# A change to a kernel

A Trainium2 kernel in Tile. Each change is traced through the code before it is run; then its result is given, and at the end why.

## The inputs

The reference program's inputs, by name, type and shape:

~~~text
x: float32 [4, 256, 256]
ctx_1024: float32 [4, 4096, 256]
L0_xattn_Wq: float32 [256, 256]
L0_xattn_bq: float32 [256]
L0_xattn_Wk: float32 [256, 256]
L0_xattn_bk: float32 [256]
L0_xattn_Wv: float32 [256, 256]
L0_xattn_bv: float32 [256]
L0_xattn_Wh: float32 [256, 256]
L0_xattn_bh: float32 [256]
L0_attn_Wqkv: float32 [256, 768]
L0_attn_bqkv: float32 [768]
L0_attn_Wout: float32 [256, 256]
L0_attn_bout: float32 [256]
L0_attn_omega: float32 [2, 16, 16, 32]
L0_attn_quad_nodes: float32 [2]
L0_attn_quad_weights: float32 [2]
L0_ffn_w_gate: int32 [768, 256]
L0_ffn_w_up: int32 [768, 256]
L0_ffn_w_down: int32 [256, 768]
~~~

## The kernel

This version passes the check below.

~~~python
import itertools
from contextlib import ExitStack
import numpy as np
import concourse.bass as bass
import concourse.tile as tile
from concourse import mybir
from concourse._compat import with_exitstack
from concourse.masks import make_identity
F32 = mybir.dt.float32
AF = mybir.ActivationFunctionType
ALU = mybir.AluOpType
AX = mybir.AxisListType
PSUM = bass.MemoryType.PSUM
ET = mybir.EngineType
P = 128
B, T, D = 4, 256, 256
S = 4096
H, HD = 16, 16
KC = D // P
NT = B * T // P
NQ = H // 4
CH = 512
NCH = S // CH
KT = CH // P
VW = H * (HD + 1) + 16
VP = 8 * (HD + 1) + 16
R, M = 2, 32
HID = 768
NH = HID // P
LN_EPS = 1e-5
@with_exitstack
def perceiver_layer(
    ctx: ExitStack, tc: tile.TileContext,
    x, ctxT, wqP, bqP, wkP, bkP, wvP, bvP, whT, bh,
    wqkv, bqkv, wout, bout, omega, nodes, weights, w_gate, w_up, w_down,
    out,
):
    nc = tc.nc
    const = ctx.enter_context(tc.tile_pool(name="const", bufs=1))
    def load(src, shape, name, dtype=F32, queue=None, pool=const):
        t = pool.tile(shape, dtype, tag=name, name=name)
        (queue or nc.scalar).dma_start(out=t, in_=src)
        return t
    xr = const.tile([P, NT, D], F32, tag="xr", name="xr")
    for t in range(NT):
        nc.scalar.dma_start(out=xr[:, t, :], in_=x[t * P : (t + 1) * P, :])
    wq_sb = load(wqP, [P, KC, NQ * P], "wq_sb")
    bq_sb = load(bqP, [P, NQ], "bq_sb")
    bk_sb = const.tile([P, KC], F32, tag="bk_sb", name="bk_sb")
    for q in range(NQ):
        for j in range(4):
            h = 4 * (q % 2) + j
            nc.gpsimd.dma_start(
                out=bk_sb[h * HD : (h + 1) * HD, q // 2 : q // 2 + 1],
                in_=bkP[32 * j + 1 : 32 * j + 1 + HD, q : q + 1],
            )
    bv_sb = load(bvP.partition_broadcast(P), [P, VW], "bv_sb")
    wh_sb = load(whT, [P, KC, D], "wh_sb")
    bh_sb = load(bh.partition_broadcast(P), [P, D], "bh_sb")
    wqkv_sb = load(wqkv, [P, KC, 3 * D], "wqkv_sb")
    bqkv_sb = load(bqkv.partition_broadcast(P), [P, 3 * D], "bqkv_sb")
    om_sb = load(omega, [P, 2, P], "om_sb")
    nod = load(nodes, [P, 1], "nod")
    wei = load(weights, [P, 1], "wei")
    wout_sb = load(wout, [P, KC, D], "wout_sb")
    bout_sb = load(bout.partition_broadcast(P), [P, D], "bout_sb")
    ident = const.tile([P, P], F32, tag="ident", name="ident")
    make_identity(nc, ident)
    eps = const.tile([P, 1], F32, tag="eps", name="eps")
    nc.gpsimd.memset(eps, LN_EPS)
    def layernorm(z, tiles, pool):
        n = len(tiles)
        mv = pool.tile([P, n, 2], F32, tag="ln_mv", name="ln_mv")
        for i, t in enumerate(tiles):
            st = pool.tile([P, 6], F32, tag="ln_st", name="ln_st")
            nc.vector.bn_stats(st, xr[:, t, :])
            nc.vector.bn_aggr(mv[:, i, :], st)
        rs = pool.tile([P, n], F32, tag="ln_rs", name="ln_rs")
        nc.scalar.activation(rs, mv[:, :, 1], AF.Sqrt, bias=eps)
        nc.vector.reciprocal(rs, rs)
        for i, t in enumerate(tiles):
            nc.vector.tensor_scalar(
                z[:, t, :], xr[:, t, :], mv[:, i, 0:1], rs[:, i : i + 1], ALU.subtract, ALU.mult
            )
    def transposed(dst, src, psum, tag):
        n = src.shape[1] // P
        ps = psum.tile([P, n, P], F32, tag=tag, name="tr")
        for k in range(n):
            nc.tensor.transpose(ps[:, k, :], src[:, k * P : (k + 1) * P], ident)
        nc.scalar.copy(dst, ps)
    cross_attention(tc, xr, ctxT, wq_sb, bq_sb, wkP, bk_sb, wvP, bv_sb, wh_sb, bh_sb,
                    ident, layernorm, transposed)
    late = ctx.enter_context(tc.tile_pool(name="late", bufs=1))
    ints = [
        load(src, shape, name, mybir.dt.int32, nc.sync, late)
        for src, shape, name in (
            (w_gate, [P, KC, HID], "wg_i"), (w_up, [P, KC, HID], "wu_i"), (w_down, [P, NH, D], "wd_i"))
    ]
    work = ctx.enter_context(tc.tile_pool(name="work", bufs=2))
    sq2s = late.tile([P, 1], F32, tag="sq2s", name="sq2s")
    nc.vector.tensor_scalar(sq2s, nod, 0.0, 2.0, ALU.max, ALU.mult)
    nc.scalar.activation(sq2s, sq2s, AF.Sqrt)
    fac = late.tile([P, 1], F32, tag="fac", name="fac")
    nc.vector.tensor_scalar(fac, wei, 0.0, 1.0 / M, ALU.max, ALU.mult)
    mask = late.tile([P, 3, P], F32, tag="mask", name="mask")
    nc.gpsimd.memset(mask, 1.0)
    for i in (0, 2):
        nc.gpsimd.affine_select(
            out=mask[:, i, :], in_=mask[:, i, :], compare_op=ALU.is_ge, fill=0.0, base=0,
            pattern=[[1, P]], channel_multiplier=-1,
        )
    z = late.tile([P, NT, D], F32, tag="z", name="z")
    zT = late.tile([P, KC, B * T], F32, tag="zT", name="zT")
    qkT = late.tile([P, 4, B * T], F32, tag="qkT", name="qkT")
    va = late.tile([P, NT, H, HD + 1], F32, tag="va", name="va")
    nc.gpsimd.memset(va[:, :, :, HD : HD + 1], 1.0)
    qk = late.tile([P, NT, 2 * D], F32, tag="qk", name="qk")
    nrm = late.tile([P, NT, 2 * H], F32, tag="nrm", name="nrm")
    att = late.tile([P, NT, D], F32, tag="att", name="att")
    with tc.tile_pool(name="ps_q", bufs=2, space=PSUM) as ps_q:
        layernorm(z, range(NT), work)
        for t in range(NT):
            ts = slice(t * P, (t + 1) * P)
            transposed(zT[:, :, ts], z[:, t, :], ps_q, "tr")
            pqk = ps_q.tile([P, 2 * D], F32, tag="pqk", name="pqk")
            pv = ps_q.tile([P, D], F32, tag="pv", name="pv")
            for ps, cols in ((pqk, slice(0, 2 * D)), (pv, slice(2 * D, 3 * D))):
                for k in range(KC):
                    nc.tensor.matmul(
                        ps, lhsT=zT[:, k, ts], rhs=wqkv_sb[:, k, cols], start=k == 0, stop=k == KC - 1
                    )
            nc.vector.tensor_tensor(qk[:, t, :], pqk, bqkv_sb[:, : 2 * D], ALU.add)
            nc.vector.tensor_tensor(
                va[:, t, :, :HD], pv.rearrange("p (h d) -> p h d", d=HD),
                bqkv_sb[:, 2 * D :].rearrange("p (h d) -> p h d", d=HD), ALU.add,
            )
            sq = work.tile([P, 2 * D], F32, tag="sq", name="sq")
            nc.gpsimd.tensor_tensor(sq, qk[:, t, :], qk[:, t, :], ALU.mult)
            nc.vector.tensor_reduce(nrm[:, t, :], sq.rearrange("p (h d) -> p h d", d=HD), AX.X, ALU.add)
        nc.scalar.activation(nrm, nrm, AF.Sqrt)
        nc.vector.tensor_scalar(nrm, nrm, 1e-12, None, ALU.max)
        nc.vector.reciprocal(nrm, nrm)
        for t in range(NT):
            qkn = work.tile([P, 2 * D], F32, tag="qkn", name="qkn")
            nc.vector.tensor_tensor(
                qkn.rearrange("p (h d) -> p h d", d=HD),
                qk[:, t, :].rearrange("p (h d) -> p h d", d=HD),
                nrm[:, t, :].unsqueeze(2).to_broadcast([P, 2 * H, HD]), ALU.mult,
            )
            transposed(qkT[:, :, t * P : (t + 1) * P], qkn, ps_q, "tr")
    with tc.tile_pool(name="ps_f", bufs=4, space=PSUM) as ps_f, \
            tc.tile_pool(name="ps_a", bufs=2, space=PSUM) as ps_a, \
            tc.tile_pool(name="ps_o", bufs=2, space=PSUM) as ps_o:
        def features(pair):
            rows = slice(32 * (pair % 4), 32 * (pair % 4) + 32)
            got = []
            for s in range(2):
                f = work.tile([P, B * T], F32, tag=f"f{s}", name=f"f{s}")
                for c in range(B * T // 512):
                    cs = slice(c * 512, (c + 1) * 512)
                    ps = ps_f.tile([P, 512], F32, tag="pf", name="pf")
                    nc.tensor.matmul(
                        ps, lhsT=om_sb[rows, pair // 4, :], rhs=qkT[rows, 2 * s + pair // 4, cs],
                        start=True, stop=True,
                    )
                    nc.vector.tensor_scalar(f[:, cs], ps, sq2s, nod, ALU.mult, ALU.subtract)
                nc.gpsimd.tensor_scalar(f, f, 20.0, -20.0, ALU.min, ALU.max)
                nc.scalar.activation(f, f, AF.Exp)
                if s == 1:
                    nc.vector.tensor_scalar(f, f, fac, None, ALU.mult)
                got.append(f)
            return got
        def attend(pair, qf, kf):
            po = ps_o.tile([P, NT, 2, HD + 1], F32, tag="po", name="po")
            for b in range(B):
                ats = []
                for j in range(2):
                    rows = slice(64 * j, 64 * j + 64)
                    t0 = b * T
                    pa = ps_a.tile([P, 3, P], F32, tag="pa", name="pa")
                    nc.tensor.matmul(
                        pa[:, 0:2, :], lhsT=kf[rows, t0 : t0 + P], rhs=qf[rows, t0 : t0 + T],
                        start=True, stop=True,
                    )
                    nc.tensor.matmul(
                        pa[:, 2, :], lhsT=kf[rows, t0 + P : t0 + T], rhs=qf[rows, t0 + P : t0 + T],
                        start=True, stop=True,
                    )
                    at = work.tile([P, 3, P], F32, tag="at", name="at", bufs=4)
                    nc.vector.tensor_tensor(at, pa, mask, ALU.mult)
                    ats.append(at)
                for j, at in enumerate(ats):
                    h = 2 * pair + j
                    nc.tensor.matmul(
                        po[:, 2 * b, j, :], lhsT=at[:, 0, :], rhs=va[:, 2 * b, h, :], start=True, stop=True
                    )
                    for i in range(2):
                        nc.tensor.matmul(
                            po[:, 2 * b + 1, j, :], lhsT=at[:, 1 + i, :], rhs=va[:, 2 * b + i, h, :],
                            start=i == 0, stop=i == 1,
                        )
            den = work.tile([P, NT, 2], F32, tag="den", name="den")
            nc.vector.tensor_scalar(den, po[:, :, :, HD], 1e-6, None, ALU.max)
            nc.vector.reciprocal(den, den)
            nc.vector.tensor_tensor(
                att[:, :, 2 * pair * HD : 2 * (pair + 1) * HD].rearrange("p t (j d) -> p t j d", d=HD),
                po[:, :, :, :HD], den.unsqueeze(3).to_broadcast([P, NT, 2, HD]), ALU.mult,
            )
        ready = features(0)
        for pair in range(H // 2):
            following = features(pair + 1) if pair + 1 < H // 2 else None
            attend(pair, *ready)
            ready = following
    wg, wu, wd = (
        late.tile(list(w.shape), F32, tag=f"w{i}", name=f"w{i}") for i, w in enumerate(ints)
    )
    for w, w_i in zip((wg, wu, wd), ints):
        nc.vector.tensor_scalar(w, w_i, 1.0 / 127.0, None, ALU.mult)
    with tc.tile_pool(name="ps_t", bufs=1, space=PSUM) as ps_t, \
            tc.tile_pool(name="ps_y", bufs=2, space=PSUM) as ps_y, \
            tc.tile_pool(name="ps_g", bufs=2, space=PSUM) as ps_g:
        for t in range(NT):
            oT = work.tile([P, KC, P], F32, tag="oT", name="oT")
            transposed(oT, att[:, t, :], ps_t, "tr")
            py = ps_y.tile([P, D], F32, tag="py", name="py")
            for k in range(KC):
                nc.tensor.matmul(py, lhsT=oT[:, k, :], rhs=wout_sb[:, k, :], start=k == 0, stop=k == KC - 1)
            y = work.tile([P, D], F32, tag="y", name="y")
            nc.vector.tensor_tensor(y, py, bout_sb, ALU.add)
            nc.gpsimd.tensor_tensor(xr[:, t, :], xr[:, t, :], y, ALU.add)
        for half in range(2):
            tiles = range(half * NT // 2, (half + 1) * NT // 2)
            layernorm(z, tiles, work)
            for t in tiles:
                transposed(zT[:, :, t * P : (t + 1) * P], z[:, t, :], ps_t, "tr")
        for half in range(2):
            tok = slice(half * 512, (half + 1) * 512)
            hT = work.tile([P, NH, 512], F32, tag="hT", name="hT")
            for n in range(NH):
                ns = slice(n * P, (n + 1) * P)
                pg = ps_g.tile([P, 512], F32, tag="pg", name="pg")
                pu = ps_g.tile([P, 512], F32, tag="pu", name="pu")
                for ps, w in ((pg, wg), (pu, wu)):
                    for k in range(KC):
                        nc.tensor.matmul(ps, lhsT=w[:, k, ns], rhs=zT[:, k, tok], start=k == 0, stop=k == KC - 1)
                sg = work.tile([P, 512], F32, tag="sg", name="sg")
                nc.scalar.activation(sg, pg, AF.Silu)
                nc.vector.tensor_tensor(hT[:, n, :], sg, pu, ALU.mult)
            for i in range(4):
                t = half * 4 + i
                pd = ps_y.tile([P, D], F32, tag="py", name="pd")
                for n in range(NH):
                    nc.tensor.matmul(
                        pd, lhsT=hT[:, n, i * P : (i + 1) * P], rhs=wd[:, n, :], start=n == 0, stop=n == NH - 1
                    )
                o = work.tile([P, D], F32, tag="o", name="o")
                nc.vector.tensor_tensor(o, pd, xr[:, t, :], ALU.add)
                nc.sync.dma_start(out=out[t * P : (t + 1) * P, :], in_=o)
def cross_attention(tc, xr, ctxT, wq_sb, bq_sb, wkP, bk_sb, wvP, bv_sb, wh_sb, bh_sb,
                    ident, layernorm, transposed):
    nc = tc.nc
    NU = B * NQ
    NR = 2 * S // (2 * P)
    LEAD = 4
    with ExitStack() as st:
        big = st.enter_context(tc.tile_pool(name="big", bufs=1))
        cpool = st.enter_context(tc.tile_pool(name="cpool", bufs=4))
        upool = st.enter_context(tc.tile_pool(name="upool", bufs=2))
        qT = big.tile([P, NQ, B * T], F32, tag="qT", name="qT")
        kts = [[big.tile([P, S], F32, tag=f"kt{i}{j}", name="kt") for j in range(2)] for i in range(2)]
        vs = [
            [big.tile([P, KT, VP], F32, tag=f"v{i}_{c}", name="v") for c in range(NCH)] for i in range(2)
        ]
        negs = [big.tile([P, 2, 4, 32], F32, tag=f"neg{i}", name="neg") for i in range(2)]
        wk_sb = big.tile([P, KC, D], F32, tag="wk_sb", name="wk_sb")
        wv_sb = big.tile([P, KC, D], F32, tag="wv_sb", name="wv_sb")
        with tc.tile_pool(name="wide", bufs=1) as wide:
            wk = wide.tile([P, KC, H, 32], F32, tag="wk", name="wk")
            nc.sync.dma_start(out=wk, in_=wkP.rearrange("p k (h r) -> p k h r", r=32))
            wv = wide.tile([P, KC, VW], F32, tag="wv", name="wv")
            nc.sync.dma_start(out=wv, in_=wvP)
            for k in range(KC):
                nc.vector.tensor_copy(
                    wk_sb[:, k, :].rearrange("p (h d) -> p h d", d=HD), wk[:, k, :, 1 : 1 + HD]
                )
                nc.vector.tensor_copy(
                    wv_sb[:, k, :].rearrange("p (h d) -> p h d", d=HD),
                    wv[:, k, : H * (HD + 1)].rearrange("p (h e) -> p h e", e=HD + 1)[:, :, :HD],
                )
        with tc.tile_pool(name="ln1", bufs=2) as ln1, tc.tile_pool(name="ps_i", bufs=2, space=PSUM) as ps_i:
            z = ln1.tile([P, NT, D], F32, tag="z1", name="z1", bufs=1)
            zT = ln1.tile([P, KC, B * T], F32, tag="zT1", name="zT1", bufs=1)
            layernorm(z, range(NT), ln1)
            for t in range(NT):
                transposed(zT[:, :, t * P : (t + 1) * P], z[:, t, :], ps_i, "tr")
            for c in range(B * T // 512):
                cs = slice(c * 512, (c + 1) * 512)
                for q in range(NQ):
                    ps = ps_i.tile([P, 512], F32, tag="pq", name="pq")
                    for k in range(KC):
                        nc.tensor.matmul(
                            ps, lhsT=wq_sb[:, k, q * P : (q + 1) * P], rhs=zT[:, k, cs],
                            start=k == 0, stop=k == KC - 1,
                        )
                    nc.vector.tensor_scalar(qT[:, q, cs], ps, bq_sb[:, q : q + 1], None, ALU.add)
        for i in range(2):
            for kt in kts[i]:
                nc.gpsimd.memset(kt, 0.0)
                for j in range(4):
                    nc.gpsimd.memset(kt[32 * j : 32 * j + 1, :], 1.0)
            for v in vs[i]:
                nc.gpsimd.memset(v, 1.0)
            nc.gpsimd.memset(negs[i], 0.0)
        small = st.enter_context(tc.tile_pool(name="small", bufs=2))
        epool = st.enter_context(tc.tile_pool(name="epool", bufs=2))
        ps_t = st.enter_context(tc.tile_pool(name="ps_t", bufs=3, space=PSUM))
        ps_m = st.enter_context(tc.tile_pool(name="ps_m", bufs=3, space=PSUM))
        ps_v = st.enter_context(tc.tile_pool(name="ps_v", bufs=1, space=PSUM))
        ps_x = st.enter_context(tc.tile_pool(name="ps_x", bufs=1, space=PSUM))
        items = [(what, p, c) for p in range(2 * B) for what in "kv" for c in range(NCH)]
        contexts = []
        loads = iter(items)
        def load_context():
            for _, p, c in itertools.islice(loads, 1):
                t = cpool.tile([P, KC, CH], F32, tag="ctx", name="ctx")
                nc.sync.dma_start(out=t, in_=ctxT[p // 2, c])
                contexts.append(t)
        def context(p, c):
            load_context()
            return contexts.pop(0)
        for _ in range(3):
            load_context()
        def key(p, c):
            m, x = p % 2, context(p, c)
            pk = ps_x.tile([P, CH], F32, tag="x", name="pk")
            for k in range(KC):
                nc.tensor.matmul(
                    pk, lhsT=wk_sb[:, k, m * P : (m + 1) * P], rhs=x[:, k, :],
                    start=k == 0, stop=k == KC - 1,
                )
            ku = upool.tile([P, CH], F32, tag="ku", name="ku")
            nc.scalar.activation(ku, pk, AF.Identity, bias=bk_sb[:, m : m + 1])
            for h in range(8):
                r0 = 32 * (h % 4) + 1
                nc.sync.dma_start(
                    out=kts[p % 2][h // 4][r0 : r0 + HD, c * CH : (c + 1) * CH],
                    in_=ku[h * HD : (h + 1) * HD, :],
                )
        def value(p, c):
            m, x = p % 2, context(p, c)
            pv = ps_x.tile([P, KT, P], F32, tag="x", name="pv")
            for i in range(KT):
                for k in range(KC):
                    nc.tensor.matmul(
                        pv[:, i, :], lhsT=x[:, k, i * P : (i + 1) * P], rhs=wv_sb[:, k, m * P : (m + 1) * P],
                        start=k == 0, stop=k == KC - 1,
                    )
            nc.scalar.copy(
                vs[p % 2][c][:, :, : 8 * (HD + 1)].rearrange("p t (h d) -> p t h d", d=HD + 1)[:, :, :, :HD],
                pv.rearrange("p t (h d) -> p t h d", d=HD),
            )
        mxs, qas, pavs, es, rows_of = {}, {}, {}, {}, {}
        def maxima(s):
            u, w = divmod(s, NR)
            b, q = divmod(u, NQ)
            c, i = divmod(w // 2, 2)
            if w == 0:
                mxs[u] = small.tile([P, 2, 4, NCH], F32, tag="mx", name="mx")
            kt, mx = kts[u // 2 % 2][u % 2], mxs[u]
            t0 = b * T + i * P
            heads = (2, 3) if w % 2 == 0 else (0, 1)
            pms = [ps_m.tile([P, CH], F32, tag="pm", name="pm") for _ in heads]
            def products():
                for j, pm in zip(heads, pms):
                    rows = slice(32 * j, 32 * j + 32)
                    nc.tensor.matmul(
                        pm, lhsT=qT[rows, q, t0 : t0 + P], rhs=kt[rows, c * CH : (c + 1) * CH],
                        start=True, stop=True,
                    )
            def reduce():
                for j, pm in zip(heads, pms):
                    nc.vector.tensor_reduce(mx[:, i, j, c : c + 1], pm, AX.X, ALU.max)
            return products, reduce
        def shift(u):
            b, q = divmod(u, NQ)
            neg = negs[u % 2]
            nc.vector.tensor_reduce(neg[:, :, :, 0], mxs.pop(u), AX.X, ALU.max, negate=True)
            def turn():
                pn = ps_x.tile([P, T], F32, tag="x", name="pn")
                for i in range(2):
                    nc.tensor.transpose(
                        pn[:, i * P : (i + 1) * P], neg[:, i].rearrange("p j r -> p (j r)"), ident
                    )
                qas[u] = small.tile([P, T], F32, tag="qa", name="qa")
                nc.vector.tensor_tensor(qas[u], pn, qT[:, q, b * T : (b + 1) * T], ALU.add)
            return turn
        def scores(r):
            u, w = divmod(r, NR)
            n, g = divmod(w, 2)
            kt, qa = kts[u // 2 % 2][u % 2], qas[u]
            pts = [ps_t.tile([P, 2, T], F32, tag="pt", name="pt") for _ in range(2)]
            def products(i):
                for j, pt in enumerate(pts):
                    rows = slice(32 * (2 * g + j), 32 * (2 * g + j) + 32)
                    ks = slice((2 * n + i) * P, (2 * n + i + 1) * P)
                    nc.tensor.matmul(pt[:, i, :], lhsT=kt[rows, ks], rhs=qa[rows, :], start=True, stop=True)
            def exps():
                for j, pt in enumerate(pts):
                    e = epool.tile([P, 2, T], F32, tag=f"e{2 * g + j}", name=f"e{2 * g + j}")
                    nc.scalar.activation(e, pt, AF.Exp, scale=0.25)
                    es[r // 2, 2 * g + j] = e
            return products, exps
        def product(n, i):
            u, w = divmod(n, NR // 2)
            q = u % NQ
            if w == 0 and i == 0:
                pavs[u] = ps_v.tile([P, T], F32, tag="pav", name="pav")
            t = 2 * w + i
            v = vs[u // 2 % 2][t // KT]
            for h in range(4):
                c0 = (4 * (q % 2) + h) * (HD + 1)
                nc.tensor.matmul(
                    pavs[u][32 * h : 32 * h + 32, :], lhsT=v[:, t % KT, c0 : c0 + 32],
                    rhs=es[n, h][:, i, :], start=t == 0, stop=t == S // P - 1,
                )
            if i == 1:
                for h in range(4):
                    del es[n, h]
        def finish(u):
            b, q = divmod(u, NQ)
            av = small.tile([P, T], F32, tag="av", name="av")
            def copy():
                nc.vector.tensor_copy(av, pavs.pop(u))
            def normalise():
                if q % 2 == 0:
                    rows_of[b] = small.tile([P, D], F32, tag="xo", name="xo")
                xo = rows_of[b]
                pt = ps_x.tile([P, 2, 4, 32], F32, tag="x", name="pt_x")
                for i in range(2):
                    nc.tensor.transpose(
                        pt[:, i].rearrange("p j r -> p (j r)"), av[:, i * P : (i + 1) * P], ident
                    )
                rd = small.tile([P, 2, 4], F32, tag="rd", name="rd")
                nc.vector.reciprocal(rd, pt[:, :, :, HD])
                on = small.tile([P, 2, 4, HD], F32, tag="on", name="on")
                nc.vector.tensor_tensor(
                    on, pt[:, :, :, :HD], rd.unsqueeze(3).to_broadcast([P, 2, 4, HD]), ALU.mult
                )
                bias = bv_sb[:, 4 * q * (HD + 1) : 4 * (q + 1) * (HD + 1)].rearrange("p (h e) -> p h e", e=HD + 1)
                for i in range(2):
                    nc.gpsimd.tensor_tensor(on[:, i], on[:, i], bias[:, :, :HD], ALU.add)
                for i in range(2):
                    for j in range(4):
                        r0 = 64 * (q % 2) + 16 * j + 8 * i
                        nc.sync.dma_start(
                            out=xo[r0 : r0 + 8, :].rearrange("a (r d) -> a r d", d=HD),
                            in_=on[:, i, j, :],
                        )
            def turn():
                oT = small.tile([P, KC, P], F32, tag="oT1", name="oT1")
                px = ps_x.tile([P, KC, P], F32, tag="x", name="px")
                for k in range(KC):
                    nc.tensor.transpose(px[:, k, :], rows_of[b][:, k * P : (k + 1) * P], ident)
                nc.vector.tensor_copy(oT, px)
                rows_of[b] = oT
            def project():
                t, oT = 2 * b + q // 2, rows_of.pop(b)
                py = ps_x.tile([P, D], F32, tag="x", name="py1")
                for k in range(KC):
                    nc.tensor.matmul(
                        py, lhsT=oT[:, k, :], rhs=wh_sb[:, k, :], start=k == 0, stop=k == KC - 1
                    )
                y = small.tile([P, D], F32, tag="y1", name="y1")
                nc.vector.tensor_tensor(y, py, bh_sb, ALU.add)
                nc.gpsimd.tensor_tensor(xr[:, t, :], xr[:, t, :], y, ALU.add)
            return [copy, normalise] + ([turn, project] if q % 2 == 1 else [])
        with tc.manual_schedule(engines={ET.PE, ET.Activation, ET.DVE, ET.SP}):
            for c in range(NCH):
                key(0, c)
            for s in range(NR + LEAD):
                products, reduce = maxima(s)
                products()
                reduce()
                if s % 4 == 1 and s < NR:
                    value(0, s // 4)
                if s == NR - 1:
                    turn = shift(0)
            turn()
            after = {}
            for r in range(NU * NR + 2):
                u, w = divmod(r, NR)
                if r < NU * NR:
                    products, exps = scores(r)
                    s = r + NR + LEAD
                    more = maxima(s) if s < NU * NR else None
                    products(0)
                    if more:
                        more[0]()
                    products(1)
                    exps()
                    if more:
                        more[1]()
                if r >= 2:
                    product(r // 2 - 1, r % 2)
                if w == 1 and u > 0:
                    pieces = finish(u - 1)
                    pieces[0]()
                    for at, piece in zip((5, 17, 21), pieces[1:]):
                        after[r + at] = piece
                if r >= NU * NR:
                    continue
                if w == NR - LEAD - 1 and u + 1 < NU:
                    after[r + 2] = shift(u + 1)
                if w % 4 == 3:
                    p = u // 2 + 1
                    if p < 2 * B:
                        (key if u % 2 == 0 else value)(p, w // 4)
                if r in after:
                    after.pop(r)()
            for r in sorted(after):
                after.pop(r)()
def _heads_apart(w, ones):
    out = np.zeros((H, 32) + w.shape[1:], w.dtype)
    out[:, 1 : 1 + HD] = w.reshape((H, HD) + w.shape[1:])
    if ones:
        out[:, 0] = 1
    return out.reshape((H * 32,) + w.shape[1:])
def _rows(w):
    return w.reshape(-1, P, w.shape[-1]).transpose(1, 0, 2)
def _laid_out(x, ctx_1024, p):
    f32 = np.float32
    wv = np.zeros((VW, D), f32)
    bv = np.zeros((VW,), f32)
    wv[: H * (HD + 1)].reshape(H, HD + 1, D)[:, :HD] = p["xattn_Wv"].reshape(H, HD, D)
    bv[: H * (HD + 1)].reshape(H, HD + 1)[:, :HD] = p["xattn_bv"].reshape(H, HD)
    bv[: H * (HD + 1)].reshape(H, HD + 1)[:, HD] = 1
    om = np.zeros((2, 4, 2, HD, 2, R, M), f32)
    by_head = p["attn_omega"].transpose(1, 2, 0, 3).reshape(2, 4, 2, HD, R, M)
    for j in range(2):
        om[:, :, j, :, j] = by_head[:, :, j]
    per_feature = lambda v: np.tile(np.repeat(v, M), 2).reshape(P, 1)
    return {
        "x": x.reshape(B * T, D),
        "ctxT": ctx_1024.reshape(B, NCH, CH, KC, P).transpose(0, 1, 4, 3, 2),
        "wqP": _rows(_heads_apart(p["xattn_Wq"], False).T),
        "bqP": _heads_apart(p["xattn_bq"], False).reshape(NQ, P).T,
        "wkP": _rows(_heads_apart(p["xattn_Wk"], False).T),
        "bkP": _heads_apart(p["xattn_bk"], True).reshape(NQ, P).T,
        "wvP": _rows(wv.T),
        "bvP": bv,
        "whT": _rows(p["xattn_Wh"].T),
        "bh": p["xattn_bh"],
        "wqkv": _rows(p["attn_Wqkv"]),
        "bqkv": p["attn_bqkv"],
        "wout": _rows(p["attn_Wout"]),
        "bout": p["attn_bout"],
        "omega": om.reshape(2, P, P).transpose(1, 0, 2),
        "nodes": per_feature(p["attn_quad_nodes"]),
        "weights": per_feature(p["attn_quad_weights"]),
        "w_gate": _rows(p["ffn_w_gate"].T),
        "w_up": _rows(p["ffn_w_up"].T),
        "w_down": _rows(p["ffn_w_down"].T),
    }
def kernel(**inputs):
    import concourse.bacc as _bacc
    from concourse.bass_utils import run_bass_kernel_spmd as _run
    params = {k[3:]: np.asarray(v) for k, v in inputs.items() if k.startswith("L0_")}
    laid_out = _laid_out(np.asarray(inputs["x"]), np.asarray(inputs["ctx_1024"]), params)
    nc = _bacc.Bacc("TRN2", target_bir_lowering=False, num_devices=1)
    arrays, args = {}, []
    for name, a in laid_out.items():
        a = np.ascontiguousarray(a)
        arrays[f"in_{name}_dram"] = a
        args.append(
            nc.dram_tensor(f"in_{name}_dram", a.shape, mybir.dt.from_np(a.dtype), kind="ExternalInput").ap()
        )
    out = nc.dram_tensor("out_0_dram", (B * T, D), F32, kind="ExternalOutput").ap()
    with tile.TileContext(nc) as tc:
        perceiver_layer(tc, *args, out)
    r = _run(nc, [arrays], core_ids=[0])
    return r.results[0]["out_0_dram"].reshape(B, T, D)
~~~

## The check

Each version is built for the chip and then run in the instruction-level simulator with its race detector on. The run must end, and the outputs must be finite and agree with the reference within bounds. A version can fail by a data race, a semaphore race, a deadlock, NaN or inf, wrong values, a read of memory that it has not written, or a refusal by the build. The simulator fills memory that was never written with NaN and refuses most reads of bytes that still belong to an earlier tile. Tile gives a tile its slot at its first write; tiles of one tag take their slots in the order in which the code first writes them, while other ready work may be reordered; a deadlock over slots is found when the kernel is built.

## Change 1, to the kernel above

~~~diff
--- before.py
+++ after.py
@@ -333,32 +333,42 @@
         def key(p, c):
             m, x = p % 2, context(p, c)
             pk = ps_x.tile([P, CH], F32, tag="x", name="pk")
-            for k in range(KC):
+            def half(k):
                 nc.tensor.matmul(
                     pk, lhsT=wk_sb[:, k, m * P : (m + 1) * P], rhs=x[:, k, :],
                     start=k == 0, stop=k == KC - 1,
                 )
-            ku = upool.tile([P, CH], F32, tag="ku", name="ku")
-            nc.scalar.activation(ku, pk, AF.Identity, bias=bk_sb[:, m : m + 1])
-            for h in range(8):
-                r0 = 32 * (h % 4) + 1
-                nc.sync.dma_start(
-                    out=kts[p % 2][h // 4][r0 : r0 + HD, c * CH : (c + 1) * CH],
-                    in_=ku[h * HD : (h + 1) * HD, :],
-                )
+            def out():
+                ku = upool.tile([P, CH], F32, tag="ku", name="ku")
+                nc.scalar.activation(ku, pk, AF.Identity, bias=bk_sb[:, m : m + 1])
+                for h in range(8):
+                    r0 = 32 * (h % 4) + 1
+                    nc.sync.dma_start(
+                        out=kts[p % 2][h // 4][r0 : r0 + HD, c * CH : (c + 1) * CH],
+                        in_=ku[h * HD : (h + 1) * HD, :],
+                    )
+            return half, out
         def value(p, c):
             m, x = p % 2, context(p, c)
             pv = ps_x.tile([P, KT, P], F32, tag="x", name="pv")
-            for i in range(KT):
-                for k in range(KC):
-                    nc.tensor.matmul(
-                        pv[:, i, :], lhsT=x[:, k, i * P : (i + 1) * P], rhs=wv_sb[:, k, m * P : (m + 1) * P],
-                        start=k == 0, stop=k == KC - 1,
-                    )
-            nc.scalar.copy(
-                vs[p % 2][c][:, :, : 8 * (HD + 1)].rearrange("p t (h d) -> p t h d", d=HD + 1)[:, :, :, :HD],
-                pv.rearrange("p t (h d) -> p t h d", d=HD),
-            )
+            def half(part):
+                for i in range(2 * part, 2 * part + 2):
+                    for k in range(KC):
+                        nc.tensor.matmul(
+                            pv[:, i, :], lhsT=x[:, k, i * P : (i + 1) * P],
+                            rhs=wv_sb[:, k, m * P : (m + 1) * P], start=k == 0, stop=k == KC - 1,
+                        )
+            def out():
+                nc.scalar.copy(
+                    vs[p % 2][c][:, :, : 8 * (HD + 1)].rearrange("p t (h d) -> p t h d", d=HD + 1)[:, :, :, :HD],
+                    pv.rearrange("p t (h d) -> p t h d", d=HD),
+                )
+            return half, out
+        def whole(item):
+            half, out = item
+            half(0)
+            half(1)
+            out()
         mxs, qas, pavs, es, rows_of = {}, {}, {}, {}, {}
         def maxima(s):
             u, w = divmod(s, NR)
@@ -476,13 +486,13 @@
             return [copy, normalise] + ([turn, project] if q % 2 == 1 else [])
         with tc.manual_schedule(engines={ET.PE, ET.Activation, ET.DVE, ET.SP}):
             for c in range(NCH):
-                key(0, c)
+                whole(key(0, c))
             for s in range(NR + LEAD):
                 products, reduce = maxima(s)
                 products()
                 reduce()
                 if s % 4 == 1 and s < NR:
-                    value(0, s // 4)
+                    whole(value(0, s // 4))
                 if s == NR - 1:
                     turn = shift(0)
             turn()
@@ -500,21 +510,23 @@
                     exps()
                     if more:
                         more[1]()
-                if r >= 2:
-                    product(r // 2 - 1, r % 2)
-                if w == 1 and u > 0:
-                    pieces = finish(u - 1)
-                    pieces[0]()
-                    for at, piece in zip((5, 17, 21), pieces[1:]):
-                        after[r + at] = piece
-                if r >= NU * NR:
-                    continue
-                if w == NR - LEAD - 1 and u + 1 < NU:
-                    after[r + 2] = shift(u + 1)
-                if w % 4 == 3:
-                    p = u // 2 + 1
-                    if p < 2 * B:
-                        (key if u % 2 == 0 else value)(p, w // 4)
+                if r % 2 == 1:
+                    if r >= 3:
+                        product(r // 2 - 1, 0)
+                        product(r // 2 - 1, 1)
+                    if w == 1 and u > 0:
+                        pieces = finish(u - 1)
+                        pieces[0]()
+                        for at, piece in zip((6, 18, 22), pieces[1:]):
+                            after[r + at] = piece
+                    if w == NR - LEAD - 1 and u + 1 < NU:
+                        after[r + 2] = shift(u + 1)
+                elif r < NU * NR and u // 2 + 1 < 2 * B:
+                    if w % 4 == 0:
+                        item = (key if u % 2 == 0 else value)(u // 2 + 1, w // 4)
+                    item[0](w % 4 // 2)
+                    if w % 4 == 2:
+                        item[1]()
                 if r in after:
                     after.pop(r)()
             for r in sorted(after):
~~~

### Trace

1. The diff, hunk by hunk.
 - `key` and `value` no longer emit their work. They take the context tile, make `pk` or `pv` (pool `ps_x`, tag `x`, `bufs=1`) and return `half, out`.
 - `whole` calls `half(0)`, `half(1)`, `out()` for the prologue.
 - The prologue calls go through `whole`.
 - The main loop does both `product` calls on odd r, moves the finish pieces to offsets (6, 18, 22), keeps `shift` at `w == NR - LEAD - 1` with `after[r + 2]`, and spreads each key or value item over w % 4 == 0 and w % 4 == 2.

2. Constants: NCH = 8, KT = 4, KC = 2, NU = 16, NR = 2*4096/256 = 32, LEAD = 4. The main loop runs r = 0..513.

3. Are the halves complete? `key.half(0)` has k = 0 with start, `half(1)` has k = 1 with stop. `value.half(0)` covers i = 0, 1 and `half(1)` i = 2, 3, each with its own start/stop pair over k. Together they cover KT = 4. In `pv` the groups follow one another in one bank and none stays open when the next starts, so a clearing of written bits hurts no partial sum. For `key`, `pk` is 512 fp32, one bank, and its group stays open between the halves; nothing else may use that bank in between.
 The closures bind `m`, `x`, `pk` and `c` per call, so no later call rebinds them.

4. `whole` in the prologue: `key(0, c)` for c = 0..7 gives the same instructions in the same order as before. For `value(0, s // 4)`, s = 1, 5, ..., 29, likewise. `turn()` after the loop comes once every item is out. The single `x` slot changes hands cleanly there.

5. Probability products. At odd r, n = r//2 - 1. First trip r = 3: n = 0; `es[0, 0..3]` were made at r = 0 (g = 0) and r = 1 (g = 1). Middle r = 33: n = 15, which is u = 0, w = 15, the last of unit 0; t = 30, 31 and stop falls on t = 31. Last r = 513: n = 255, unit 15, w = 15. All 256 values of n are covered.
 Exponent tiles: `epool` has two slots per tag. The exps for n + 1 are written by r = 2n + 3, just before `product(n)`, and n + 2 comes after. Two slots suffice.

6. `pav` has one slot. At r = 33, `product(15, ...)` runs, then `finish(0)` and its copy. The next `pav` is made at r = 35 by `product(16, 0)`. The release precedes it in code order. At r = 513, u = 16 and w = 1, so `finish(15)` runs; its leftovers at 519, 531, 535 go to the closing loop. That is sound.

7. Are the key writes too early or too late? `key(p)` runs during u = 2p - 2 and writes `kts[p % 2]`, last read by unit 2p - 3, earlier in code. `maxima` for unit 2p starts at s = 64p, so r = 64p - 36, which is w = 28 of u = 2p - 2; it reads chunk 0, written at w = 2. Chunk 7 goes out at w = 30 and is read 28 rounds later. For `value`, `vs[p % 2]` was last read by unit 2p - 3, whose products end at w = 1 of u = 2p - 2, and the writes fall in u = 2p - 1. Both close.
 Context tiles: three loaded ahead plus the one in use is four, and `cpool` has `bufs=4`. Each item ends at w % 4 == 2 before the next `context` call at w % 4 == 0.

8. Who else takes tag `x` while an item is half done? The slot is held from `item[0](0)` at w % 4 == 0 until `item[1]()` at w % 4 == 2, so the exposed round is w % 4 == 1 (and the tails of the two even rounds). Users: `pt_x` in `normalise`, `px` in `turn`, `py1` in `project`, `pn` in the `turn` of `shift`.
 - The finish pieces start from w = 1, so they land on w = 7, 19, 23. All are 3 mod 4, after an item is out and before the next begins. These are clear.
 - `shift` is called at w = 27 and places its turn with `after[r + 2] = shift(u + 1)`, so at w = 29. 29 % 4 = 1, which is the exposed round.

9. That round by hand, u = 0.
 - r = 27: odd, w = 27 = 32 - 4 - 1 and 1 < 16, so `after[29]` gets the turn of `shift(1)`. Its maxima are complete: s = 27 + 36 = 63 is unit 1's last.
 - r = 28: even, u//2 + 1 = 1 < 8, w % 4 == 0, so `item = key(1, 7)` and `item[0](0)`. This matmul with start writes `pk`, which takes the only `x` slot.
 - r = 29: odd; products, then `if r in after` pops the turn. It transposes into `pn`, tag `x`, a first write that needs the slot `pk` holds.
 - r = 30: `item[0](28 + 2 = 30; 30 % 4 // 2 = 1)` issues the second matmul into `pk`, then `item[1]()` reads it on ScalarE.

10. Can anything break the wait? `pk` is released only after its last accessor, the activation in `out`, which needs `half(1)`. The `half(1)` matmul comes after the `pn` transposes in code, and the loop sits in `tc.manual_schedule(engines={ET.PE, ...})`, which lists PE; the tensor queue therefore keeps that order. The Trainium skill also states that TensorE matmuls start and complete in program order and that only weight loads are pulled ahead. So the transposes wait on `pk`'s release, and that release waits on a matmul behind them. `ps_x` has `bufs=1`, so no second slot exists.
 Could the slot instead be shared, giving wrong sums? Slot handling does not give a live tile's bytes away, so the outcome is a cycle, not an overwrite.

11. Is it only one unit? For every u < 14 an item straddles w = 29, `value` on odd u as on even. The first meeting is already u = 0. In the earlier version the item began and ended within w = 31 and the turn at w = 29 met a free slot.

12. Remaining places: PSUM banks number 3 + 3 + 1 + 1 = 8, unchanged. Operands, engines and shapes are those of the earlier lines. No new unwritten read appears; `item` is set at w = 0 before its use at w = 2. Nothing else competes with the finding.

13. Weighing: the circular wait on the `x` slot at r = 28..30 holds on every schedule, since PE order is fixed and the pool has one slot. The slot allocation should find it while the kernel is being built, before any value could be wrong. The forecast is a deadlock.

Verdict before the run: it deadlocks (chance of passing: 3 in 100).

### Result

The version deadlocked.

~~~text
DeadlockException: Deadlock detected!
Tile pn_1479 (needed by I-1480, InstMatmult from kernel.py::401) is waiting for a slot of tag 'x' of pool 'ps_x' (bufs=1); all of that tag's slots are held by pk_1453.
If the tiles on a line above must be live at the same time, raise bufs= for their tag or give some of them another tag.
  line 590, in kernel: with tile.TileContext(nc) as tc:
~~~

## Trying a fix

Steps 8 to 10 found this fault. `pn_1479` is the tile of `shift(1)`'s turn at r = 29, needed by transpose I-1480; `pk_1453` is `key(1, 7)`'s half-filled tile, holding tag `x` of `ps_x` (bufs=1). The turn needs a round with w % 4 == 3.

~~~diff
--- before.py
+++ after.py
@@ -521,5 +521,5 @@
                             after[r + at] = piece
                     if w == NR - LEAD - 1 and u + 1 < NU:
-                        after[r + 2] = shift(u + 1)
+                        after[r + 4] = shift(u + 1)
                 elif r < NU * NR and u // 2 + 1 < 2 * B:
                     if w % 4 == 0:
~~~

The turn moves to w = 31, after `item[1]()` at w = 30 and before the next item at w = 0, so its slot wait rests only on earlier instructions. `qas[u + 1]` is set at the end of that round, just before `scores` looks it up at w = 0. The finish pieces keep w = 7, 19 and 23, so no key of `after` is overwritten. No tile or byte is added; what remains is a fault that the build stopped before reaching. Chance of passing: 93 in 100.

The patched version passed the check.

The run confirms that the patched version builds and agrees with the reference; it was not run on a chip. The patch cures the fault and keeps the split. "The turn needs a round with w % 4 == 3" is too strong: w = 28, before `item[0](0)`, would also serve, and so would the end of w = 30, after `item[1]()`. Given up are the rounds w = 30 and 31 that lay between the turn and the first `scores` of its unit, also for u = 14, where no item runs.

## Why change 1 failed

The deciding rule is that a live tile keeps its slot until its last accessor is done; the result's own message shows `pk_1453` holding the only slot while `pn_1479` waits for it. PE is listed in `tc.manual_schedule`, so a first write that waits for the slot cannot let the matmul behind it go first. Before the change the same `after[r + 2]` line was safe, because each item began and ended in one round, w % 4 == 3.

On a chip. The build stops while the instructions are being ordered, so no program exists and nothing reaches a chip.

The trace in hindsight. Steps 8 to 10 decided it, and their finding holds. One aside in step 8 is false: it counts the tails of both even rounds as exposed, but at w % 4 == 2 the piece from `after` runs after `item[1]()`, when the item's last accessor is already in the order. Only the tail at w % 4 == 0 is exposed. The result settles the doubt in step 10 over a shared slot: the build reports a wait, not an overwrite.

Step 7 has one wrong number: "Chunk 7 goes out at w = 30 and is read 28 rounds later". It goes out at r = 64p - 34. Unit 2p first reads it at s = 64p + 28, which is r = 64p - 8, so 26 rounds later. Its conclusion stands. Step 11 words one point wrongly: the straddling item is a `value` on odd u only, and on even u it is a `key`.

The pass of the patched version, which keeps the split halves and the paired `product` calls, agrees with steps 3, 5 and 6. It also bears out step 12, that nothing else competes with the finding.

To carry over. When work on a single-slot PSUM tile is split over several rounds of a manually ordered loop, list every other first write of that tag, deferred ones included. For each that falls between the tile's first write and its last read, check that no access the held tile still needs stands behind it in a fixed engine order, or depends on something that does.
